# Light attention phase: ordering of the scalar engine's evacuation of the second projection unit against the score matmuls of the same trip

A Trainium2 kernel in raw Bass, reviewed for correctness before it was run.

## The reference

~~~python
import numpy as np
import jax
import jax.numpy as jnp
def _softmax(x, axis=-1):
    return jax.nn.softmax(x, axis=axis)
def _gelu(x):
    return jax.nn.gelu(x, approximate=True)
def _silu(x):
    return jax.nn.silu(x)
def _sigmoid(x):
    return jax.nn.sigmoid(x)
def _layernorm(x, axis=-1, eps=1e-05):
    m = jnp.mean(x, axis=axis, keepdims=True)
    v = jnp.var(x, axis=axis, keepdims=True)
    return (x - m) / jnp.sqrt(v + eps)
def _scatter_add(tgt, idx, src, axis=0):
    return tgt.at[idx].add(src)
def _segment_sum(src, seg, n):
    return jax.ops.segment_sum(src, seg, n)
kernel_name = 'mk_seq_preln_d1_jaxref_r2_08388b'
def setup_inputs(seed: int=0):
    np.random.seed(seed)
    _w = jnp.asarray
    def _L0_attn_setup():
        import jax, jax.numpy as jnp
        import numpy as np
        BATCH, L, D_MODEL, STATE_DIM = (8, 1024, 512, 64)
        DT = 0.1
        key = jax.random.key(seed)
        k1, k2, k3 = jax.random.split(key, 3)
        x = jax.random.normal(k1, (BATCH, L, D_MODEL), dtype=jnp.float32)
        log_A = jnp.zeros((D_MODEL, STATE_DIM), dtype=jnp.float32)
        B_param = jax.random.normal(k2, (D_MODEL, STATE_DIM), dtype=jnp.float32) * 0.01
        C = jax.random.normal(k3, (D_MODEL, STATE_DIM), dtype=jnp.float32) * 0.01
        D = jnp.ones((D_MODEL,), dtype=jnp.float32)
        return {'x': x, 'log_A': log_A, 'B_param': B_param, 'C': C, 'D': D}
    _L0_attn_in = _L0_attn_setup()
    def _L0_ffn_setup():
        import jax, jax.numpy as jnp
        import numpy as np
        DIM = 512
        HEADS = 8
        DH = 64
        HDH = HEADS * DH
        SEQ = 4096
        BATCH = 2
        WIN = 64
        N_ITERS = 50
        EPS = 1.0
        NQ = 512
        NKV = 1024
        FETCH_K = 9.0 / 8.0
        def rmsnorm(x, g):
            n = jnp.maximum(jnp.sqrt(jnp.sum(x * x, axis=-1, keepdims=True)), 1e-12)
            return x / n * DIM ** 0.5 * g
        def layernorm(x, g, b):
            m = jnp.mean(x, axis=-1, keepdims=True)
            v = jnp.mean((x - m) ** 2, axis=-1, keepdims=True)
            return (x - m) / jnp.sqrt(v + 1e-05) * g + b
        def coor_descent(s, k_eff):
            logk = jnp.log(jnp.float32(k_eff))
            def body(carry, _):
                a, b = carry
                sb = (s + b) / EPS
                a = EPS * (logk - jax.nn.logsumexp(sb, axis=-1, keepdims=True))
                b = -jax.nn.relu(s + a)
                return ((a, b), None)
            init = (jnp.zeros_like(s[..., :1]), -s)
            (a, b), _ = jax.lax.scan(body, init, None, length=N_ITERS)
            return jnp.exp((s + a + b) / EPS)
        def route(x, routing_token, num_tokens, k_eff):
            s = jnp.einsum('bnd,rd->brn', x, routing_token)[:, 0]
            scores = coor_descent(s, k_eff)
            sel_scores, sel_idx = jax.lax.top_k(scores, num_tokens)
            sel_scores = sel_scores + jax.lax.stop_gradient(1.0 - sel_scores)
            return (sel_scores, sel_idx)
        def light_attn(x, ln_g, ln_b, w_qkv, w_out):
            b, n, _ = x.shape
            xn = layernorm(x, ln_g, ln_b)
            q, k, v = jnp.split(xn @ w_qkv, 3, axis=-1)
            def towin(t):
                return t.reshape(b, n // WIN, WIN, HEADS, DH).transpose(0, 3, 1, 2, 4)
            q, k, v = (towin(q), towin(k), towin(v))
            def around(t):
                pad = jnp.pad(t, ((0, 0), (0, 0), (1, 1), (0, 0), (0, 0)))
                return jnp.concatenate([pad[:, :, :-2], pad[:, :, 1:-1], pad[:, :, 2:]], axis=3)
            kk, vv = (around(k), around(v))
            nw = n // WIN
            wvalid = jnp.pad(jnp.ones((nw,), bool), (1, 1))
            kmask = jnp.concatenate([jnp.repeat(wvalid[:-2, None], WIN, 1), jnp.repeat(wvalid[1:-1, None], WIN, 1), jnp.repeat(wvalid[2:, None], WIN, 1)], axis=1)
            sim = jnp.einsum('bhnwd,bhnWd->bhnwW', q * DH ** (-0.5), kk)
            sim = jnp.where(kmask[None, None, :, None, :], sim, -jnp.finfo(sim.dtype).max)
            attn = jax.nn.softmax(sim, axis=-1)
            o = jnp.einsum('bhnwW,bhnWd->bhnwd', attn, vv)
            o = o.transpose(0, 2, 3, 1, 4).reshape(b, n, HDH)
            return o @ w_out
        def heavy_attn(xq, ctx, scores_kv, rms_g, w_q, w_kv, null_kv, w_out):
            b = xq.shape[0]
            xq = rmsnorm(xq, rms_g)
            ctx = rmsnorm(ctx, rms_g)
            q = (xq @ w_q).reshape(b, -1, HEADS, DH).transpose(0, 2, 1, 3)
            kv = jnp.einsum('bni,ihd->bhnd', ctx, w_kv)
            k, v = (kv[..., :DH], kv[..., DH:])
            v = v * scores_kv[:, None, :, None]
            nk = jnp.broadcast_to(null_kv[0][None, :, None, :], (b, HEADS, 1, DH))
            nv = jnp.broadcast_to(null_kv[1][None, :, None, :], (b, HEADS, 1, DH))
            k = jnp.concatenate([nk, k], axis=2)
            v = jnp.concatenate([nv, v], axis=2)
            sim = jnp.einsum('bhqd,bhkd->bhqk', q * DH ** (-0.5), k)
            attn = jax.nn.softmax(sim, axis=-1)
            o = jnp.einsum('bhqk,bhkd->bhqd', attn, v)
            o = o.transpose(0, 2, 1, 3).reshape(b, -1, HDH)
            return o @ w_out
        def forward(x, ln_g, ln_b, w_qkv_l, w_out_l, null_q, rt_q, rt_kv, rms_g, w_q_h, w_kv_h, null_kv, w_out_h):
            light = light_attn(x, ln_g, ln_b, w_qkv_l, w_out_l)
            sq, iq = route(x, rt_q, NQ, min(NQ * FETCH_K, SEQ))
            skv, ikv = route(x, rt_kv, NKV, min(NKV * FETCH_K, SEQ))
            batch_idx = jnp.arange(x.shape[0])[:, None]
            xq = x[batch_idx, iq]
            xkv = x[batch_idx, ikv]
            routed_out = heavy_attn(xq, xkv, skv, rms_g, w_q_h, w_kv_h, null_kv, w_out_h)
            routed_out = routed_out * sq[..., None]
            out = jnp.broadcast_to(null_q, x.shape)
            out = out.at[batch_idx, iq].set(routed_out)
            return light + out
        key = jax.random.key(seed)
        ks = jax.random.split(key, 10)
        p = lambda i, shape: jax.random.normal(ks[i], shape, jnp.float32) * 0.02
        return dict(x=jax.random.normal(ks[0], (BATCH, SEQ, DIM), jnp.float32), ln_g=jnp.ones((DIM,), jnp.float32), ln_b=jnp.zeros((DIM,), jnp.float32), w_qkv_l=p(1, (DIM, 3 * HDH)), w_out_l=p(2, (HDH, DIM)), null_q=jax.random.normal(ks[3], (DIM,), jnp.float32), rt_q=jax.random.normal(ks[4], (1, DIM), jnp.float32), rt_kv=jax.random.normal(ks[5], (1, DIM), jnp.float32), rms_g=jnp.ones((DIM,), jnp.float32), w_q_h=p(6, (DIM, HDH)), w_kv_h=p(7, (DIM, HEADS, 2 * DH)), null_kv=jax.random.normal(ks[8], (2, HEADS, DH), jnp.float32), w_out_h=p(9, (HDH, DIM)))
    _L0_ffn_in = _L0_ffn_setup()
    _d = {'L0_attn_x': _L0_attn_in['x'], 'L0_attn_log_A': _L0_attn_in['log_A'], 'L0_attn_B_param': _L0_attn_in['B_param'], 'L0_attn_C': _L0_attn_in['C'], 'L0_attn_D': _L0_attn_in['D'], 'L0_ffn_ln_g': _L0_ffn_in['ln_g'], 'L0_ffn_ln_b': _L0_ffn_in['ln_b'], 'L0_ffn_w_qkv_l': _L0_ffn_in['w_qkv_l'], 'L0_ffn_w_out_l': _L0_ffn_in['w_out_l'], 'L0_ffn_null_q': _L0_ffn_in['null_q'], 'L0_ffn_rt_q': _L0_ffn_in['rt_q'], 'L0_ffn_rt_kv': _L0_ffn_in['rt_kv'], 'L0_ffn_rms_g': _L0_ffn_in['rms_g'], 'L0_ffn_w_q_h': _L0_ffn_in['w_q_h'], 'L0_ffn_w_kv_h': _L0_ffn_in['w_kv_h'], 'L0_ffn_null_kv': _L0_ffn_in['null_kv'], 'L0_ffn_w_out_h': _L0_ffn_in['w_out_h']}
    _x0 = _d['L0_attn_x']
    _d['L0_attn_x'] = jax.random.normal(jax.random.fold_in(jax.random.key(seed), 1), (8, 2048, 512), dtype=_x0.dtype)
    del _x0
    return _d
def reference(L0_attn_x, L0_attn_log_A, L0_attn_B_param, L0_attn_C, L0_attn_D, L0_ffn_ln_g, L0_ffn_ln_b, L0_ffn_w_qkv_l, L0_ffn_w_out_l, L0_ffn_null_q, L0_ffn_rt_q, L0_ffn_rt_kv, L0_ffn_rms_g, L0_ffn_w_q_h, L0_ffn_w_kv_h, L0_ffn_null_kv, L0_ffn_w_out_h):
    def _L0_attn_ref(x, log_A, B_param, C, D):
        import jax, jax.numpy as jnp
        import numpy as np
        BATCH, L, D_MODEL, STATE_DIM = (8, 1024, 512, 64)
        DT = 0.1
        batch, seq_len, d_model = x.shape
        A = -jnp.exp(log_A)
        A_bar = jnp.exp(DT * A)
        B_bar = (A_bar - 1.0) / A * B_param
        t = jnp.arange(seq_len, dtype=x.dtype)
        powers = jnp.exp(jnp.log(A_bar)[:, :, None] * t)
        K = jnp.einsum('dn,dnl->dl', C * B_bar, powers)
        x_t = jnp.swapaxes(x, 1, 2)
        fft_size = 2 * seq_len
        K_fft = jnp.fft.rfft(K, n=fft_size, axis=-1)
        x_fft = jnp.fft.rfft(x_t, n=fft_size, axis=-1)
        y = jnp.fft.irfft(K_fft[None] * x_fft, n=fft_size, axis=-1)[:, :, :seq_len]
        y = y + D[:, None] * x_t
        return jnp.swapaxes(y, 1, 2)
    def _L0_ffn_ref(x, ln_g, ln_b, w_qkv_l, w_out_l, null_q, rt_q, rt_kv, rms_g, w_q_h, w_kv_h, null_kv, w_out_h):
        import jax, jax.numpy as jnp
        import numpy as np
        DIM = 512
        HEADS = 8
        DH = 64
        HDH = HEADS * DH
        SEQ = 4096
        BATCH = 2
        WIN = 64
        N_ITERS = 50
        EPS = 1.0
        NQ = 512
        NKV = 1024
        FETCH_K = 9.0 / 8.0
        def rmsnorm(x, g):
            n = jnp.maximum(jnp.sqrt(jnp.sum(x * x, axis=-1, keepdims=True)), 1e-12)
            return x / n * DIM ** 0.5 * g
        def layernorm(x, g, b):
            m = jnp.mean(x, axis=-1, keepdims=True)
            v = jnp.mean((x - m) ** 2, axis=-1, keepdims=True)
            return (x - m) / jnp.sqrt(v + 1e-05) * g + b
        def coor_descent(s, k_eff):
            logk = jnp.log(jnp.float32(k_eff))
            def body(carry, _):
                a, b = carry
                sb = (s + b) / EPS
                a = EPS * (logk - jax.nn.logsumexp(sb, axis=-1, keepdims=True))
                b = -jax.nn.relu(s + a)
                return ((a, b), None)
            init = (jnp.zeros_like(s[..., :1]), -s)
            (a, b), _ = jax.lax.scan(body, init, None, length=N_ITERS)
            return jnp.exp((s + a + b) / EPS)
        def route(x, routing_token, num_tokens, k_eff):
            s = jnp.einsum('bnd,rd->brn', x, routing_token)[:, 0]
            scores = coor_descent(s, k_eff)
            sel_scores, sel_idx = jax.lax.top_k(scores, num_tokens)
            sel_scores = sel_scores + jax.lax.stop_gradient(1.0 - sel_scores)
            return (sel_scores, sel_idx)
        def light_attn(x, ln_g, ln_b, w_qkv, w_out):
            b, n, _ = x.shape
            xn = layernorm(x, ln_g, ln_b)
            q, k, v = jnp.split(xn @ w_qkv, 3, axis=-1)
            def towin(t):
                return t.reshape(b, n // WIN, WIN, HEADS, DH).transpose(0, 3, 1, 2, 4)
            q, k, v = (towin(q), towin(k), towin(v))
            def around(t):
                pad = jnp.pad(t, ((0, 0), (0, 0), (1, 1), (0, 0), (0, 0)))
                return jnp.concatenate([pad[:, :, :-2], pad[:, :, 1:-1], pad[:, :, 2:]], axis=3)
            kk, vv = (around(k), around(v))
            nw = n // WIN
            wvalid = jnp.pad(jnp.ones((nw,), bool), (1, 1))
            kmask = jnp.concatenate([jnp.repeat(wvalid[:-2, None], WIN, 1), jnp.repeat(wvalid[1:-1, None], WIN, 1), jnp.repeat(wvalid[2:, None], WIN, 1)], axis=1)
            sim = jnp.einsum('bhnwd,bhnWd->bhnwW', q * DH ** (-0.5), kk)
            sim = jnp.where(kmask[None, None, :, None, :], sim, -jnp.finfo(sim.dtype).max)
            attn = jax.nn.softmax(sim, axis=-1)
            o = jnp.einsum('bhnwW,bhnWd->bhnwd', attn, vv)
            o = o.transpose(0, 2, 3, 1, 4).reshape(b, n, HDH)
            return o @ w_out
        def heavy_attn(xq, ctx, scores_kv, rms_g, w_q, w_kv, null_kv, w_out):
            b = xq.shape[0]
            xq = rmsnorm(xq, rms_g)
            ctx = rmsnorm(ctx, rms_g)
            q = (xq @ w_q).reshape(b, -1, HEADS, DH).transpose(0, 2, 1, 3)
            kv = jnp.einsum('bni,ihd->bhnd', ctx, w_kv)
            k, v = (kv[..., :DH], kv[..., DH:])
            v = v * scores_kv[:, None, :, None]
            nk = jnp.broadcast_to(null_kv[0][None, :, None, :], (b, HEADS, 1, DH))
            nv = jnp.broadcast_to(null_kv[1][None, :, None, :], (b, HEADS, 1, DH))
            k = jnp.concatenate([nk, k], axis=2)
            v = jnp.concatenate([nv, v], axis=2)
            sim = jnp.einsum('bhqd,bhkd->bhqk', q * DH ** (-0.5), k)
            attn = jax.nn.softmax(sim, axis=-1)
            o = jnp.einsum('bhqk,bhkd->bhqd', attn, v)
            o = o.transpose(0, 2, 1, 3).reshape(b, -1, HDH)
            return o @ w_out
        def forward(x, ln_g, ln_b, w_qkv_l, w_out_l, null_q, rt_q, rt_kv, rms_g, w_q_h, w_kv_h, null_kv, w_out_h):
            light = light_attn(x, ln_g, ln_b, w_qkv_l, w_out_l)
            sq, iq = route(x, rt_q, NQ, min(NQ * FETCH_K, SEQ))
            skv, ikv = route(x, rt_kv, NKV, min(NKV * FETCH_K, SEQ))
            batch_idx = jnp.arange(x.shape[0])[:, None]
            xq = x[batch_idx, iq]
            xkv = x[batch_idx, ikv]
            routed_out = heavy_attn(xq, xkv, skv, rms_g, w_q_h, w_kv_h, null_kv, w_out_h)
            routed_out = routed_out * sq[..., None]
            out = jnp.broadcast_to(null_q, x.shape)
            out = out.at[batch_idx, iq].set(routed_out)
            return light + out
        return forward(x, ln_g, ln_b, w_qkv_l, w_out_l, null_q, rt_q, rt_kv, rms_g, w_q_h, w_kv_h, null_kv, w_out_h)
    x = L0_attn_x
    x = x + _L0_attn_ref(_layernorm(x, axis=-1), L0_attn_log_A, L0_attn_B_param, L0_attn_C, L0_attn_D)
    x = x + _L0_ffn_ref(_layernorm(x, axis=-1), L0_ffn_ln_g, L0_ffn_ln_b, L0_ffn_w_qkv_l, L0_ffn_w_out_l, L0_ffn_null_q, L0_ffn_rt_q, L0_ffn_rt_kv, L0_ffn_rms_g, L0_ffn_w_q_h, L0_ffn_w_kv_h, L0_ffn_null_kv, L0_ffn_w_out_h)
    return x
_drawn_inputs = setup_inputs
def setup_inputs(seed=0):
    import zlib
    import numpy as np
    out = dict(_drawn_inputs(seed))
    spreads = {'L0_attn_log_A': (0.0, 0.8),
     'L0_attn_D': (1.0, 0.2),
     'L0_ffn_ln_g': (1.0, 0.6),
     'L0_ffn_ln_b': (0.0, 0.8),
     'L0_ffn_rms_g': (1.0, 0.6)}
    factors = {'L0_attn_B_param': 8.0,
     'L0_attn_C': 8.0,
     'L0_ffn_w_qkv_l': 4.854,
     'L0_ffn_w_out_l': 4.631,
     'L0_ffn_rt_kv': 8.0,
     'L0_ffn_w_q_h': 8.0,
     'L0_ffn_w_kv_h': 8.0,
     'L0_ffn_null_kv': 8.0,
     'L0_ffn_w_out_h': 8.0}
    for name, (base, spread) in spreads.items():
        noise = np.random.default_rng([zlib.crc32(name.encode()), seed]).standard_normal(out[name].shape)
        drawn = base * np.exp(spread * noise) if base else spread * noise
        out[name] = jnp.asarray(drawn.astype(out[name].dtype))
    for name, factor in factors.items():
        out[name] = (out[name] * factor).astype(out[name].dtype)
    return out
~~~

## The kernel before

This version failed with a data race:

~~~text
RaceCondition: Single-core race (core 0)
WRITE(l_k_t) without proper synchronization with prior op READ(l_k_t) which is PE instruction #2675, but this WRITE is only synchronized with PE instructions through #2674.
Prior Instruction I-6016 :  PE Matmult out=[dt.float32@l_ps_s_set:[[2048, 64], [1, 192]]] in=[dt.float32@l_k_t_set+448:[[4096, 64], [1, 192]], dt.float32@l_q_t_set:[[2048, 64], [1, 64]]] start_tensor_calc=True stop_tensor_calc=True tile_size=(64, 64) tile_position=(0, 0) 
Current Instruction I-12149 : ACT Activation wait:S[l_u2_made]>=9 out=[dt.float32@l_k_t_set:[[4096, 128], [1, 512]]] in=[dt.float32@l_ps_a_set:[[512, 128], [1, 512]], dt.float32@w_bias_k_set:[[4, 128], [1, 1]], 1, 0] func=ActivationFunctionType.Identity  update:S[l_u2_kept]++1
~~~

Parts that the change does not touch are left out, as marked.

~~~python
from contextlib import ExitStack
import numpy as np
import concourse.bass as bass
import concourse.mybir as mybir
F32 = mybir.dt.float32
I32 = mybir.dt.int32
U32 = mybir.dt.uint32
BF16 = mybir.dt.bfloat16
F32R = mybir.dt.float32r
ALU = mybir.AluOpType
ACT = mybir.ActivationFunctionType
AX_X = mybir.AxisListType.X
P = 128
BATCH, SEQ, DIM, STATE = 8, 2048, 512, 64
HEADS, DH = 8, 64
HDH = HEADS * DH
QKV = 3 * HDH
WIN = 64
PAIRS = HEADS // 2
CHUNK = P
NCH = SEQ // CHUNK
TILES = BATCH * NCH
KC = DIM // P
DT = 0.1
EPS = 1e-5
N_ITERS = 50
NQ, NKV = 512, 1024
K_EFF_Q, K_EFF_KV = 576.0, 1152.0
CPAIRS = DIM // 2
SUB = 16
SPAIRS = SUB // 2
NSUB = DIM // SUB
SUBS_PER_GROUP = P // SUB
KPAD = 2 * CHUNK - 1
def open_tensors(nc, ctx, dtype=F32):
    def sb(name, shape, dt=dtype):
        return ctx.enter_context(nc.sbuf_tensor(name, shape, dt))
    def ps(name, shape, dt=dtype):
        return ctx.enter_context(nc.psum_tensor(name, shape, dt))
    def sem(name):
        return ctx.enter_context(nc.semaphore(name))
# ... lines 42 to 207 left out
FINISH_STEPS = 11
# ... lines 209 to 230 left out
def conv_phase(nc, x, keep, kpad, x2, first_group, first_in, new_sem, spent):
    COLS = NCH * BATCH
    x2_v = x2.rearrange("b (c p) d -> c p b d", p=P)
    groups = DIM // P
    BANKS = (0, 2, 1, 3)
    with ExitStack() as ctx:
# ... lines 237 to 272 left out
        with nc.Block() as block:
            @block.sync
            def _(sp):
# ... lines 276 to 287 left out
                for g in range(1, groups):
                    for k in range(4):
                        store_quarter(g - 1, k)
                        if k >= 1 and g + 1 < groups:
                            load_quarter(g + 1, k - 1)
                    if g + 1 < groups:
# ... lines 294 to 299 left out
            def _(v):
                HALF = SUB // 2
# ... lines 302 to 452 left out
def light_weights_phase(nc, ln_g, ln_b, w_qkv, w_out, null_q, rt_q, rt_kv, w, spent):
    with ExitStack() as ctx:
# ... lines 455 to 466 left out
        BIAS, ROW = 1, 2
        G_Q, QKV_LO = 1, 1 + KC
        BIAS_KEPT, WIDE, OUT_LO, ROW_KEPT = range(QKV_LO + 1, QKV_LO + 5)
# ... lines 470 to 538 left out
RING = 8
AHEAD = 8
GT = 4
GROUP = GT * P
# ... lines 543 to 547 left out
def light_phase(nc, x2, out, w, keep, s_all):
    x2_t = x2.rearrange("b (c p) d -> (b c) p d", p=P)
    out_t = out.rearrange("b (c p) d -> (b c) p d", p=P)
    with ExitStack() as ctx:
# ... lines 552 to 596 left out
        ZEROED = 5
        ident = keep["ident"]
        LO, HI = slice(0, WIN), slice(WIN, P)
        SIDE, MAIN, BOTH = slice(0, WIN), slice(WIN, WIN + P), slice(0, WIN + P)
# ... lines 601 to 606 left out
        def key_runs(j, win):
# ... lines 608 to 616 left out
            return [(WIN, at, P), (0, (at + P) % end, WIN)]
        def units(j):
            r = (j + 1) % GT
            if r == 0:
# ... lines 621 to 637 left out
        with nc.Block() as block:
# ... lines 639 to 657 left out
                        sp.dma_start(xin[:, j % AHEAD, :], x2_t[g + AHEAD]).then_inc(x_in[j % AHEAD], 16)
                steps(sp, body)
                for i in range(2):
                    sp.wait_ge(res_out[i], 16 * TILES // 2)
            @block.tensor
            def _(pe):
                def transpose_x(g, j):
                    wait(pe, x_normed, g + 1)
                    if isinstance(g, int) and g < 12:
                        wait(pe, xt_kept, g)
                    for k in range(KC):
                        last = nc.tensor.transpose(ps_c[:, k * P:(k + 1) * P], xn[:, k * P:(k + 1) * P],
                                                   ident[:, :])
                    last.then_inc(xt_made, 1)
                def unit(bank, what, made):
                    kind, n, group = what
                    tokens = slice(group % 2 * GROUP, (group % 2 + 1) * GROUP)
                    for k in range(KC):
                        if kind == "v":
                            mine = slice(tokens.start + n * P, tokens.start + (n + 1) * P)
                            left = xt_hi[:, k, mine], xt_lo[:, k, mine]
                            right = w["qkv_hi"][:, k, 2 * HDH:QKV], w["qkv_lo"][:, k, 2 * HDH:QKV]
                        else:
                            at = (HDH if kind == "k" else 0) + n * P
                            left = w["qkv_hi"][:, k, at:at + P], w["qkv_lo"][:, k, at:at + P]
                            right = xt_hi[:, k, tokens], xt_lo[:, k, tokens]
                        last = product(nc, bank[:, :], left, right, k == 0, k == KC - 1)
                    last.then_inc(made, 1)
                def first_unit(g, j):
                    if isinstance(g, int) and g < 12:
                        wait(pe, u1_kept, g - 4)
                    unit(ps_b, units(j)[0], u1_made)
                def scores_ready(g, j):
                    wait(pe, exp_made, 2 * (g - 7))
                    wait(pe, u1_kept, done(g - 3 if (j + 1) % GT == 0 else g - 4))
                    wait(pe, u2_kept, done(g - 3))
                    wait(pe, u3_kept, done(g - 3))
                def scores(j):
                    t = (j - 7) % NCH
                    for pair in range(PAIRS):
                        for h, win in ((0, 0), (1, 1), (0, 1), (1, 0)):
                            rows = slice(h * DH, (h + 1) * DH)
                            for col, key, n in key_runs(t, win):
                                last = nc.tensor.matmul(
                                    ps_s[win * WIN:(win + 1) * WIN, h, pair, col:col + n],
                                    q_t[rows, pair, t % GT * P + win * WIN:t % GT * P + (win + 1) * WIN],
                                    k_t[rows, pair, key:key + n], start=True, stop=True)
                    last.then_inc(s_made, 1)
                def turn_main(bank, j, h, made):
                    for pair in range(PAIRS):
                        last = nc.tensor.transpose(bank[:, pair * P:(pair + 1) * P], prob[j % 2][:, h, pair, MAIN],
                                                   ident[:, :])
                    last.then_inc(made, 1)
                def turn_side(j):
                    for n in range(HEADS):
                        side, cols = prob[j % 2][:, n // PAIRS, n % PAIRS, SIDE], slice(n * WIN, (n + 1) * WIN)
                        if j != NCH - 1:
                            last = nc.tensor.matmul(ps_c[LO, cols], side, ident[:, HI], start=True, stop=True)
                        if j != 0:
                            last = nc.tensor.matmul(ps_c[HI, cols], side, ident[:, LO], start=True, stop=True)
                    last.then_inc(side_made, 1)
                def attend(j):
                    for keys, probs in ((val[:, j % RING], pt_main), (val_side[:, j % 2], pt_side)):
                        for n in range(HEADS):
                            h, pair = n % 2, n // 2
                            last = nc.tensor.matmul(ps_d[h * DH:(h + 1) * DH, pair * P:(pair + 1) * P],
                                                    keys[:, n * DH:(n + 1) * DH], probs[:, h, pair, :],
                                                    start=(probs is pt_main and pair == 0),
                                                    stop=(probs is pt_side and pair == PAIRS - 1), skip_group_check=True)
                    last.then_inc(o_made, 1)
                pe.wait_ge(zeroed, ZEROED)
                transpose_x(0, 0)
                def body(g, j, live):
                    if live(4):
                        wait(pe, main0_kept, g - 8)
                        first_unit(g, j)
                    if live(10):
                        wait(pe, o_kept, g - 9)
                        wait(pe, xt_kept, done(g + 1))
                        for k in range(KC):
                            last = product(nc, ps_c[:, :], (at_hi[:, k, :], at_lo[:, k, :]),
                                           (w["out_hi"][:, k, :], w["out_lo"][:, k, :]), k == 0, k == KC - 1)
                        last.then_inc(out_made, 1)
                    if live(3):
                        wait(pe, main1_kept, g - 8)
                        wait(pe, xt_kept, done(g + 1))
                        if live(7):
                            scores_ready(g, j)
                        unit(ps_a, units(j)[1], u2_made)
                    elif live(7):
                        scores_ready(g, j)
                    if live(7):
                        scores(j)
                    if live(9):
                        t = (j - 9) % NCH
                        wait(pe, main0_kept, g - 8)
                        wait(pe, main1_kept, g - 8)
                        wait(pe, side_kept, g - 8)
                        wait(pe, u3_kept, done(g - 3))
                        wait(pe, side_in[(j - 9) % 2], (g - j) * 16 + 32 * ((j - 9) // 2 + 1))
                        attend(t)
                    if live(8):
                        t = (j - 8) % NCH
                        wait(pe, p_normed, 2 * (g - 7))
                        wait(pe, res_made, g - 9)
                        turn_side(t)
                        wait(pe, u1_kept, done(g - 3))
                        turn_main(ps_b, t, 0, main0_made)
                        wait(pe, u2_kept, done(g - 2))
                        turn_main(ps_a, t, 1, main1_made)
                    if live(3):
                        wait(pe, o_kept, g - 8)
                        unit(ps_d, units(j)[2], u3_made)
                    if live(-1):
                        wait(pe, side_kept, g - 7)
                        transpose_x(g + 1, j + 1)
                steps(pe, body)
            def unit_target(what):
                kind, n, group = what
                if kind == "v":
                    return val[:, (group * GT + n) % RING, :]
                if kind == "k":
                    return k_t[:, n, group % 2 * GROUP:(group % 2 + 1) * GROUP]
                return q_t[:, n, :]
            @block.scalar
            def _(act):
                def layernorms(g, j, stats):
                    one = columns(g, 1)
                    wait(act, stats_made, stats)
                    wait(act, dot_step, 2 * g)
                    nc.scalar.activation(x2n[:, :], xin[:, j % AHEAD, :], ACT.Identity,
                                         scale=keep["rstd2"][:, one], bias=keep["shift2"][:, one])
                    nc.scalar.activation(xn[:, :], xin[:, j % AHEAD, :], ACT.Identity,
                                         scale=keep["rstd23"][:, one], bias=keep["shift23"][:, one]).then_inc(x_normed, 1)
                def keep_xt(g, j):
                    wait(act, xt_made, g + 1)
                    nc.scalar.activation(xt_hi[:, :, j % RING * P:(j % RING + 1) * P],
                                         ps_c[:, :].rearrange("p (k t) -> p k t", k=KC), ACT.Identity).then_inc(xt_hi_kept, 1)
                def roots(done):
                    wait(act, square_made, done)
                    nc.scalar.activation(root[:, :, :], square[:, :, :], ACT.Sqrt).then_inc(root_made, GT)
                def keep_unit(bank, what, kept):
                    if what[0] == "v":
                        nc.scalar.activation(unit_target(what), bank[:, :], ACT.Identity).then_inc(kept, 1)
                    else:
                        nc.scalar.activation(unit_target(what), bank[:, :], ACT.Identity,
                                             bias=w["bias_" + what[0]][:, what[1]:what[1] + 1]).then_inc(kept, 1)
                act.wait_ge(zeroed, ZEROED)
                roots(GT)
                layernorms(0, 0, GT)
                keep_xt(0, 0)
                def exps(g, t, h):
                    wait(act, max_made, 2 * (g - 7) + h + 1)
                    for rows, cols in windows_of(t):
                        for pair in range(PAIRS):
                            last = nc.scalar.activation(
                                prob[t % 2][rows, h, pair, cols], ps_s[rows, h, pair, cols], ACT.Exp,
                                bias=neg_max[rows, t % 2, h, pair:pair + 1],
                                accum_out=total[rows, t % 2, h, pair:pair + 1])
                    last.then_inc(exp_made, 1)
                def body(g, j, live):
                    if live(-1):
                        layernorms(g + 1, (j + 1) % NCH, (g - j) + GT * ((j + 1) // GT + 1))
                    if live(3):
                        wait(act, u2_made, g - 2)
                        if units(j)[1][0] == "q" and live(7):
                            wait(act, s_made, g - 6)
                        keep_unit(ps_a, units(j)[1], u2_kept)
                    if live(9):
                        wait(act, o_made, g - 8)
                        nc.scalar.activation(at_hi[:, :, :].rearrange("p k t -> p (k t)"), ps_d[:, :],
                                             ACT.Identity).then_inc(o_hi_kept, 1)
                    if live(7):
                        exps(g, (j - 7) % NCH, 0)
                    if live(8):
                        wait(act, main1_made, g - 7)
                        nc.scalar.activation(pt_main[:, 1, :, :].rearrange("p a q -> p (a q)"), ps_a[:, :],
                                             ACT.Identity).then_inc(main1_kept, 1)
                    if live(7):
                        exps(g, (j - 7) % NCH, 1)
                    if live(-1):
                        keep_xt(g + 1, j + 1)
                    if j % GT == 0 and live(-7):
                        roots((g - j) + GT * ((j + 4) // GT + 1))
                steps(act, body)
            @block.vector
            def _(v):
                for buf in prob:
                    nc.vector.memset(buf[:, :, :, :].rearrange("p h a n -> p (h a n)"), 0.0).then_inc(zeroed, 1)
                nc.vector.memset(dots[:, :, :].rearrange("p r n -> p (r n)"), 0.0).then_inc(zeroed, 1)
                nc.vector.memset(pt_side[:, :, :, :].rearrange("p h a q -> p (h a q)"), 0.0).then_inc(zeroed, 1)
                nc.vector.memset(val_side[:, :, :].rearrange("p r n -> p (r n)"), 0.0).then_inc(zeroed, 1)
                v.wait_ge(zeroed, ZEROED)
                def keep_xt_lo(g, j):
                    mine = slice(j % RING * P, (j % RING + 1) * P)
                    wait(v, xt_hi_kept, g + 1)
                    nc.vector.tensor_tensor(xt_lo[:, :, mine], ps_c[:, :].rearrange("p (k t) -> p k t", k=KC),
                                            xt_hi[:, :, mine].bitcast(F32), ALU.subtract).then_inc(xt_kept, 1)
                def keep_unit(bank, what, kept):
                    if what[0] == "v":
                        nc.vector.tensor_copy(unit_target(what), bank[:, :]).then_inc(kept, 1)
                    else:
                        nc.vector.tensor_scalar(unit_target(what), bank[:, :], w["bias_" + what[0]][:, what[1]:what[1] + 1],
                                                None, ALU.add).then_inc(kept, 1)
                def tile_stats(t, j, passes):
                    wait(v, x_in[j % AHEAD], passes)
                    nc.vector.bn_stats(bn[:, j // GT % 2, j % GT, :], xin[:, j % AHEAD, :]).then_inc(bn_made, 1)
                def stat_chain(at):
                    done = 0
                    def step(ins):
                        nonlocal done
                        done += 1
                        ins.then_inc(stat_step, 1)
                        v.wait_ge(stat_step, at + done)
                    return step
                def squares(first, j, at):
                    step, halves, mean = stat_chain(at), bn[:, j // GT % 2], keep["mean2"][:, columns(first, GT)]
                    wait(v, bn_made, first + GT)
                    step(nc.vector.tensor_tensor(mean, halves[:, :, 1], halves[:, :, 4], ALU.add))
                    step(nc.vector.tensor_tensor(dev[:, :], halves[:, :, 1], halves[:, :, 4], ALU.subtract))
                    step(nc.vector.tensor_scalar(mean, mean, 0.5, None, ALU.mult))
                    step(nc.vector.scalar_tensor_tensor(out=dev[:, :], in0=dev[:, :], scalar=0.25, in1=dev[:, :],
                                                        op0=ALU.mult, op1=ALU.mult))
                    step(nc.vector.tensor_tensor(var[:, :], halves[:, :, 2], halves[:, :, 5], ALU.add))
                    step(nc.vector.scalar_tensor_tensor(out=var[:, :], in0=var[:, :], scalar=1.0 / DIM, in1=dev[:, :],
                                                        op0=ALU.mult, op1=ALU.add))
                    step(nc.vector.tensor_scalar(square[:, 0, :], var[:, :], EPS, None, ALU.add))
                    step(nc.vector.reciprocal(dev[:, :], square[:, 0, :]))
                    step(nc.vector.tensor_tensor(var[:, :], var[:, :], dev[:, :], ALU.mult))
                    step(nc.vector.tensor_scalar(square[:, 1, :], var[:, :], EPS, None, ALU.add))
                    nc.vector.tensor_scalar(square[:, 2, :], var[:, :], float(DIM), 1e-24, ALU.mult,
                                            ALU.max).then_inc(square_made, GT)
                def divisors(first, j, at, roots_done):
                    step, one = stat_chain(at + 10), columns(first, GT)
                    wait(v, root_made, roots_done)
                    step(nc.vector.reciprocal(root[:, :, :], root[:, :, :]))
                    step(nc.vector.tensor_tensor(newton[:, :, :], root[:, :, :], root[:, :, :], ALU.mult))
                    step(nc.vector.tensor_tensor(newton[:, :, :], newton[:, :, :], square[:, :, :], ALU.mult))
                    step(nc.vector.tensor_scalar(newton[:, :, :], newton[:, :, :], -0.5, 1.5, ALU.mult, ALU.add))
                    step(nc.vector.tensor_tensor(root[:, :, :], root[:, :, :], newton[:, :, :], ALU.mult))
                    nc.vector.tensor_copy(keep["rstd2"][:, one], root[:, 0, :])
                    nc.vector.tensor_tensor(keep["rstd23"][:, one], root[:, 0, :], root[:, 1, :], ALU.mult)
                    nc.vector.scalar_tensor_tensor(out=keep["rms_scale"][:, one], in0=root[:, 2, :],
                                                   scalar=float(np.float32(DIM ** 0.5)), in1=root[:, 0, :],
                                                   op0=ALU.mult, op1=ALU.mult)
                    step(nc.vector.scalar_tensor_tensor(out=keep["shift2"][:, one], in0=keep["mean2"][:, one], scalar=-1.0,
                                                        in1=root[:, 0, :], op0=ALU.mult, op1=ALU.mult))
                    nc.vector.tensor_tensor(keep["shift23"][:, one], keep["shift2"][:, one], root[:, 1, :],
                                            ALU.mult).then_inc(stats_made, GT)
                STAT_STEPS = 16
                def chain_at(g, j, tiles):
                    return (g - j) * (STAT_STEPS // GT) + (j + tiles) // GT * STAT_STEPS
                def routing_dots(g, j):
                    wait(v, x_normed, g + 1)
                    for r in range(2):
                        wait(v, dot_step, 2 * g + r)
                        nc.vector.tensor_tensor_reduce(dot_out[:, :], x2n[:, :], w["rt"][:, r], 1.0, 0.0,
                                                       ALU.mult, ALU.add, dots[:, r, j:j + 1]).then_inc(dot_step, 1)
                    if j == NCH - 1:
                        first = g - j
                        at = slice(first, first + NCH) if isinstance(g, int) else bass.ds(first, NCH)
                        wait(v, dot_step, 2 * g + 2)
                        nc.vector.tensor_copy(s_all[:, :, at], dots[:, :, :])
                for t in range(7):
                    tile_stats(t, t, 16)
                squares(0, 0, 0)
                divisors(0, 0, 0, GT)
                keep_xt_lo(0, 0)
                routing_dots(0, 0)
                def keep_side(j):
                    for rows, at, cut in ((LO, slice(WIN, P), j == NCH - 1), (HI, slice(0, WIN), j == 0)):
                        to = pt_side[rows, :, :, at]
                        if cut:
                            last = nc.vector.memset(to, 0.0)
                        else:
                            last = nc.vector.tensor_copy(to, ps_c[rows, :].rearrange("p (h a q) -> p h a q", h=2, q=WIN))
                    last.then_inc(side_kept, 1)
                def body(g, j, live):
                    first_query = units(j)[0][:2] == ("q", 0)
                    if live(4) and not first_query:
                        wait(v, u1_made, g - 3)
                        keep_unit(ps_b, units(j)[0], u1_kept)
                    if live(10):
                        wait(v, out_made, g - 9)
                        wait(v, x_plus, g - 9)
                        wait(v, res_out[j % 2], (g - j) * 8 + 16 * ((j - 10) // 2))
                        nc.vector.tensor_tensor(res[:, j % 2, :], ps_c[:, :], xres[:, j % 2, :], ALU.add).then_inc(res_made, 1)
                    if live(7):
                        t = (j - 7) % NCH
                        wait(v, s_made, g - 6)
                        for h in range(2):
                            for rows, cols in windows_of(t):
                                last = nc.vector.tensor_reduce(neg_max[rows, t % 2, h, :], ps_s[rows, h, :, cols], AX_X, ALU.max,
                                                               negate=True)
                            last.then_inc(max_made, 1)
                    if live(4) and first_query:
                        wait(v, u1_made, g - 3)
                        keep_unit(ps_b, units(j)[0], u1_kept)
                    if live(9):
                        wait(v, o_hi_kept, g - 8)
                        nc.vector.tensor_tensor(at_lo[:, :, :].rearrange("p k t -> p (k t)"), ps_d[:, :],
                                                at_hi[:, :, :].bitcast(F32).rearrange("p k t -> p (k t)"),
                                                ALU.subtract).then_inc(o_kept, 1)
                    if live(8):
                        wait(v, side_made, g - 7)
                        keep_side((j - 8) % NCH)
                        wait(v, main0_made, g - 7)
                        nc.vector.tensor_copy(pt_main[:, 0, :, :].rearrange("p a q -> p (a q)"),
                                              ps_b[:, :]).then_inc(main0_kept, 1)
                    if j % GT == 1 and live(-6):
                        divisors(g + 3, j + 3, chain_at(g, j, 3), (g - j) + GT * ((j + 3) // GT + 1))
                    if live(3):
                        wait(v, u3_made, g - 2)
                        keep_unit(ps_d, units(j)[2], u3_kept)
                    if live(7):
                        wait(v, exp_made, 2 * (g - 6))
                        nc.vector.reciprocal(inv[:, t % 2], total[:, t % 2]).then_inc(inv_made, 1)
                    if live(-1):
                        keep_xt_lo(g + 1, j + 1)
                        routing_dots(g + 1, (j + 1) % NCH)
                    if live(-7):
                        tile_stats(g + 7, (j + 7) % NCH, (g - j) * 2 + 16 * ((j + 7) // AHEAD + 1))
                        if j % GT == 0:
                            squares(g + 4, (j + 4) % NCH, chain_at(g, j, 4))
                steps(v, body)
            @block.gpsimd
            def _(pool):
                pool.wait_ge(zeroed, ZEROED)
                def body(g, j, live):
                    if live(9):
                        at = (j - 9) % 2
# ... lines 989 to 998 left out
ROUTES = 2
ROWS = ROUTES * BATCH
QB, KVB = NQ // P, NKV // P
BIG_BIT = 30
def heavy_weights(nc, ctx, rms_g, w_q, w_kv, null_kv, w_out, null_q, w):
# ... lines 1004 to 1011 left out
    LOADS = 8
# ... lines 1013 to 1052 left out
def routing_phase(nc, s_all, keep, lists, weights):
    COLS = ROWS * NCH
    HI = max(QB, KVB)
    PARTS = 2 + 3 * 3
    with ExitStack() as ctx:
# ... lines 1058 to 1109 left out
        SCORES_TURNED, MAX_TURNED, MAX_SPREAD, MASKS_TURNED, TIES_COUNTED, PLACES_COUNTED = range(1, 7)
        MAX_MADE, MAX_WIDE, MASKS_MADE, TIES_IN, CHOSEN_IN, WHAT_MADE = range(1, 7)
# ... lines 1112 to 1117 left out
        MADE = 12
        ITER_STEPS = 2 * ROUTES
        BIT_STEPS = 4 * ROUTES
        LOG_K = [float(np.float32(np.log(np.float32(k)))) for k in (K_EFF_Q, K_EFF_KV)]
# ... lines 1122 to 1376 left out
def heavy_phase(nc, x2, out, w, keep, lists, shared):
    out_rows = out.rearrange("b n d -> (b n) d")
    x2_rows = x2.rearrange("b n d -> (b n) d")
    GROUPS = 1 + NKV // (GT * P)
    ROWT = GT * GROUPS
    KVG = GROUPS - 1
    KT = NKV // P
    SLOTS = 4
    STEPS = QB * HEADS
    LAST = BATCH * QB - 1
    HALF = KT // 2
    with ExitStack() as ctx:
# ... lines 1389 to 1441 left out
        with nc.Block() as block:
# ... lines 1443 to 1488 left out
            def _(pe):
# ... lines 1490 to 1549 left out
                def attend(b, pair, half):
                    qt, k = pair // PAIRS, pair % PAIRS
                    pe.wait_ge((pt_kept_dve, pt_kept_act)[half], b * STEPS + 2 * pair + 2)
                    if k == 0 and half == 0:
                        wait(pe, o_read, b * QB + qt)
                    for n in range(half * HALF, (half + 1) * HALF):
# ... lines 1556 to 1580 left out
                def sequence(b, before, after):
                    pe.wait_ge(xt_kept, b * ROWT + GT)
                    for a in range(PAIRS):
                        if a == 1 and before:
                            project_out(b - 1, QB - 1)
                        if a == 3:
# ... lines 1587 to 1589 left out
                    for g in range(1, GROUPS):
# ... lines 1591 to 1599 left out
                        for t in range(GT):
                            if t == 2 and g + 1 < GROUPS:
                                for n in range((g + 1) * GT, (g + 2) * GT):
                                    turn_rows(b, n)
                            if t == 3 and g + 1 == GROUPS:
                                scores(b, 0)
                            pe.wait_ge(lo_kept, b * ROWT + g * GT + t + 1)
                            project_v(b, g, t)
                    scores(b, 1)
                    for i in range(STEPS + 2):
                        if i < STEPS:
                            turn_probs(b, i)
                        if i + 2 < STEPS:
                            scores(b, i + 2)
                        elif i < STEPS and after:
                            for n in range(2):
                                turn_rows(b + 1, (i + 2 - STEPS) * 2 + n)
                        if i % HEADS == 0 and i > 0:
                            turn_null(b, i // HEADS - 1)
                        if i >= 2:
                            attend(b, (i - 2) // 2, i % 2)
                        if i % HEADS == 1 and i > HEADS:
                            turn_inv(b, i // HEADS - 1)
                        if i % HEADS == 2 and i > HEADS:
                            project_out(b, i // HEADS - 1)
                for n in range(GT):
# ... lines 1626 to 1629 left out
            def _(act):
# ... lines 1631 to 1657 left out
                def sequence(b, before, after):
# ... lines 1659 to 1663 left out
                    for g in range(1, GROUPS):
                        for a in range(PAIRS):
                            keep_hi(b, g * 8 - 4 + a, k2, slice((g - 1) * GT * P, g * GT * P), a)
                        for t in range(GT):
                            if t == 2 and g + 1 < GROUPS:
                                for n in range((g + 1) * GT, (g + 2) * GT):
                                    keep_rows(b, n)
                            if t == 3 and g + 1 == GROUPS:
                                exponential(b, 0)
                            act.wait_ge(projected, b * 20 + g * 8 + t + 1)
                            nc.scalar.activation(val[:, (g - 1) * GT + t, :], bank(t), ACT.Identity,
                                                 scale=entry("factor", b, g * GT + t)).then_inc(v_kept, 1)
                    for i in range(STEPS):
# ... lines 1677 to 1681 left out
                        nc.scalar.activation(probs_t[i % 4][:, HALF:, :], ps_t[1][:, :, :],
                                             ACT.Identity).then_inc(pt_kept_act, 1)
                        if i >= STEPS - 2 and after:
                            for n in range(2):
                                keep_rows(b + 1, (i + 2 - STEPS) * 2 + n)
                        if i % HEADS == HEADS - 2:
                            qt = i // HEADS
                            act.wait_ge(gap_made, b * QB + qt + 1)
                            nc.scalar.activation(null_exp[:, qt % 2, :], null_gap[:, qt % 2, :], ACT.Exp).then_inc(null_exp_made, 1)
                        if i % HEADS == 0 and i > 0:
                            keep_null(b, i // HEADS - 1)
                    keep_null(b, QB - 1)
# ... lines 1694 to 1697 left out
            def _(v):
# ... lines 1699 to 1743 left out
                def sequence(b, before, after):
# ... lines 1745 to 1748 left out
                    for a in range(PAIRS):
                        if a == 2 and before:
                            keep_result(b - 1, QB - 1)
                        if a == 3:
# ... lines 1753 to 1771 left out
                    for i in range(STEPS + 2):
                        if i < STEPS:
# ... lines 1774 to 1776 left out
                            nc.vector.tensor_copy(probs_t[i % 4][:, 0:HALF, :], ps_t[0][:, :, :]).then_inc(pt_kept_dve, 1)
                        if i % HEADS == 2 and i > HEADS:
                            divide(b, i // HEADS - 1)
                        if i + 2 < STEPS:
                            maximum(b, i + 2)
                        if after and STEPS - HEADS <= i < STEPS - HEADS + GT:
                            normalise(b + 1, i + HEADS - STEPS)
                        if after and STEPS - 2 <= i < STEPS:
                            for n in range(2):
                                keep_rows_lo(b + 1, (i + 2 - STEPS) * 2 + n)
                        qt = i // HEADS
                        if i % HEADS == HEADS - 3 and i < STEPS:
                            v.wait_ge(max_made, b * STEPS + i + 3)
                            nc.vector.tensor_tensor(null_gap[:, qt % 2, :], neg_max[:, qt % 2, :], neg_null[:, qt, :],
                                                    ALU.subtract).then_inc(gap_made, 1)
                        if i % HEADS == HEADS - 1 and i < STEPS:
                            v.wait_ge(null_exp_made, b * QB + qt + 1)
                            v.wait_ge(exp_made, b * STEPS + i + 1)
# ... lines 1795 to 1797 left out
                            nc.vector.reciprocal(inv[:, qt % 2, :], inv[:, qt % 2, :]).then_inc(inv_step, 1)
                        if i % HEADS == 1 and i > HEADS:
                            add_null(b, qt - 1)
                        if i % HEADS == 3 and i > HEADS:
                            keep_result(b, qt - 1)
                for n in range(GT):
# ... lines 1804 to 1809 left out
def ssm_then_routed_attention(nc, x, log_A, B_param, C, D, ln_g, ln_b, w_qkv, w_out, null_q, rt_q, rt_kv,
                              rms_g, w_q_h, w_kv_h, null_kv, w_out_h, out):
    kpad = nc.dram_tensor("taps_padded", (DIM, KPAD), F32, kind="Internal").ap()
    x2 = nc.dram_tensor("x2", (BATCH, SEQ, DIM), F32, kind="Internal").ap()
    with ExitStack() as whole:
        sb, _, _ = open_tensors(nc, whole)
        keep = {"ident": sb("ident", [P, P]), "steps": sb("steps", [P, P + 1])}
        with ExitStack() as convolution:
# ... lines 1818 to 1822 left out
            first_in = convolution.enter_context(nc.semaphore("cx_in0"))
# ... lines 1824 to 1846 left out
_INS = ["L0_attn_x", "L0_attn_log_A", "L0_attn_B_param", "L0_attn_C", "L0_attn_D", "L0_ffn_ln_g", "L0_ffn_ln_b",
        "L0_ffn_w_qkv_l", "L0_ffn_w_out_l", "L0_ffn_null_q", "L0_ffn_rt_q", "L0_ffn_rt_kv", "L0_ffn_rms_g",
        "L0_ffn_w_q_h", "L0_ffn_w_kv_h", "L0_ffn_null_kv", "L0_ffn_w_out_h"]
_OUT = (BATCH, SEQ, DIM)
def kernel(**inputs):
# ... lines 1852 to 1857 left out
    for name in _INS:
        a = _np.ascontiguousarray(inputs[name])
        arrays[f"in_{name}_dram"] = a
        args.append(nc.dram_tensor(f"in_{name}_dram", a.shape, _mybir.dt.from_np(a.dtype), kind="ExternalInput").ap())
    args.append(nc.dram_tensor("out_dram", _OUT, _mybir.dt.float32, kind="ExternalOutput").ap())
# ... lines 1863 to 1865 left out
~~~

## The change

The windowed-attention phase is a hand-synchronised pipeline in which each trip projects three of the twelve q, k and v units of a four-tile group while scoring, normalising and attending older tiles. The scalar engine moves the second unit from `ps_a` into `q_t`, `k_t` or `val`. The change makes it wait for the trip's scores on the two trips of each group where that unit replaces data the scores still read: the first `k` unit and the `q` unit. On the other two trips it still evacuates without waiting, so projection and scores stay overlapped.

~~~diff
--- before.py
+++ after.py
@@ -819,9 +819,9 @@
                     if live(-1):
                         layernorms(g + 1, (j + 1) % NCH, (g - j) + GT * ((j + 1) // GT + 1))
                     if live(3):
                         wait(act, u2_made, g - 2)
-                        if units(j)[1][0] == "q" and live(7):
+                        if live(7) and (j + 1) % GT in (0, 3):
                             wait(act, s_made, g - 6)
                         keep_unit(ps_a, units(j)[1], u2_kept)
                     if live(9):
                         wait(act, o_made, g - 8)
~~~

## The check

The check is the build for the chip, then a run in the instruction-level simulator with its race detector on. The run must end, and the outputs must be finite and agree with the reference within bounds. The ways it can end:

A. it passes
B. a data race: two accesses to the same memory (SBUF, PSUM or DRAM) that nothing orders, a PSUM bank conflict among them
C. a semaphore race: a wait that different increments can meet, or an increment or clear that is not ordered with a wait and can change what the wait sees
D. deadlock or hang: instructions wait on each other for ever, whether the build finds the cycle, the simulator stops, or the run times out
E. NaN or inf turns up in an output or on the way
F. wrong values: finite, but they differ from the reference by more than the check allows
G. a read of memory that was never written or still holds another tile's data, or an access out of bounds
H. the build refuses the kernel: no space, an operand or instruction that the hardware rules do not allow, or a check of the builder such as low-precision accumulation
I. the chip stops the program with an error

## The review, before the run

**The reported race.** At trip g=11 the tensor engine issues `unit(ps_a, units(j)[1], u2_made)` and then `scores(j)` for tile 4. Window 0 of that tile reads `k_t` keys 448..639. The scalar engine, released by `u2_made >= 9`, writes the `k` unit n=0 of group 2 into columns 0..511 of `k_t`. Columns 448..511 overlap.

**Is the new wait strong enough?** `s_made` rises once per trip, on the last score matmul, and reaches 1 at trip 7. Trip g therefore gives g-6. `wait(act, s_made, g - 6)` covers every score matmul of the same trip, since matmuls complete in order (the Trainium skill, "TensorE: Matmul & The Clock Gate").

**Are residues 0 and 3 enough?** The `units` table is partly hidden, so it is inferred.
- Group G's units run from u2 of trip 4G+3 to u1 of trip 4G+7.
- `k_t` holds two groups, so group G overwrites group G-2. The last reader of G-2 is tile 4(G-1), scored at trip 4G+3, which has residue 0.
- At residues 1 and 2 the scored tiles read only group G-1 keys. The scalar engine has also already passed the trip 4G+3 wait.
- `q_t` has one slot. Its old group is last read at trip 4G+6 (residue 3), where the new test keeps the wait that the old `"q"` test gave.
- `scores_ready` demands the same trip's `u1_kept` at residue 0, which places the last q unit there in u1. That leaves the other three q units at residue 3.

**The vector engine's writers.** u3 is kept after `wait(v, s_made, g - 6)` in the same trip. `first_query` delays the first q unit past that wait. The other u1 writes follow the previous trip's `s_made` wait in program order.

**`val`.** Tile 4G-6 is attended at trip 4G+3, and its second half serves the side read of tile 4G-5, attended at 4G+4. A v unit in u2 at residue 2 is issued at trip 4G+5, after both. The hidden side copies are covered by the `side_in` wait before `attend`.

**Deadlock.** At residue 0 the scores of trip g need:
- `exp_made` 2(g-7), plus `u2_kept` and `u3_kept` at g-3, all from trip g-1;
- `main1_kept` g-8 and `xt_kept` g+1, also from trip g-1;
- `u1_kept` g-3, written by the vector engine first thing in trip g, after a `u1_made` that the tensor engine issues earlier in that trip.

None of these needs the scalar engine's trip-g `u2_kept`. The first tensor wait on that value, `done(g - 2)` before `turn_main(ps_a, ...)`, comes after `scores`. No cycle forms.

**Ends of the run.** At trip 3 `live(7)` is false, so no score is awaited. The first new wait is trip 7, for `s_made >= 1`. The last u2 trip is 130 (j=2, residue 3), so the tail has no residue-0 u2 trip and no wait for an absent increment.

**PSUM.** `ps_a` is rewritten only after `u2_kept` or `main1_kept`. `ps_s` is rewritten after both exponentials, and its h halves lie in different banks, so maximum and exponential do not meet. `ps_d` alternates on `u3_kept` and `o_kept`. `ps_b` alternates on `u1_kept` and `main0_kept`. `ps_c` is guarded by `xt_kept`, `res_made` and `side_kept`.

**Other buffers.** Overwriting an `xt_hi` slot waits for a transpose issued after the last unit that reads it. `prob` reuse is ordered by `main1_made`. `total` is ordered by `max_made`, and `inv` through `side_made`.

**Numerics and build.** No arithmetic, shape or allocation changes. The same wait form is already used at residue 3.

**Least trusted place.** The failing run stopped at trip 11. The second use of the `val` ring, the batch boundary, the register-held trips and the later routing and heavy phases are not vouched for by that run, and parts of them are hidden.

Chances: A 0.80, B 0.09, C 0.01, D 0.03, E 0.01, F 0.03, G 0.01, H 0.01, I 0.01.

Forecast: A.

## The result

The version failed with a data race.

~~~text
PsumBankConflict: PSUM bank conflict (core 0): PE WRITE(l_ps_c) and the earlier DVE READ(l_ps_c) both use PSUM bank 6, partitions 0-31, and nothing orders them: the earlier instruction is DVE instruction #3215 and engine PE is only synchronized with DVE instructions through #3214. Two engines may not access one 2048-byte PSUM bank within the same 32-partition quadrant at the same time, reads included and whether or not their bytes overlap (here partitions 0-63 on DVE and 0-127 on PE): the bank is one single-ported RAM per partition and the hardware does not arbitrate. On trn2 the NEFF runs to completion and NRT reports TRAINIUM_NC_ERROR_TYPE_PSUM_COLLISION (NRT_EXEC_COMPLETED_WITH_ERR, code 1004), a colliding read can return corrupted data and a colliding Activation or DVE write is mostly dropped; measured for every pairing of a PE write, an Activation read or write and a DVE read or write in one block, clean across quadrants and across banks. Order the two with a semaphore wait, or put them on different banks. (neuron-cc's scheduler fences such pairs, in a pass concourse does not run; Tile serializes the accesses to each PSUM bank.)
Prior Instruction I-15663 : DVE TensorCopy wait:S[l_side_made]>=124 out=[dt.float32@l_pt_side_set+64:[[1024, 64], [128, 8], [1, 64]]] in=[dt.float32@l_ps_c_set:[[512, 64], [1, 512]]] 
Current Instruction I-11620 :  PE Matmult wait:S[l_xt_kept]>=128 out=[dt.float32@l_ps_c_set:[[512, 128], [1, 512]]] in=[dt.float32r@w_out_hi_set:[[2048, 128], [1, 512]], dt.float32r@l_at_hi_set:[[512, 128], [1, 128]]] start_tensor_calc=True stop_tensor_calc=False tile_size=(128, 128) tile_position=(0, 0) 
Prior Instruction Traceback:
  File 
~~~

## The repair

A later version passed the same check. Against the failing version:

~~~diff
--- before.py
+++ after.py
@@ -728,18 +728,20 @@
                 pe.wait_ge(zeroed, ZEROED)
                 transpose_x(0, 0)
                 def body(g, j, live):
                     if live(4):
                         wait(pe, main0_kept, g - 8)
                         first_unit(g, j)
                     if live(10):
                         wait(pe, o_kept, g - 9)
                         wait(pe, xt_kept, done(g + 1))
+                        if not live(0):
+                            wait(pe, side_kept, done(g - 8))
                         for k in range(KC):
                             last = product(nc, ps_c[:, :], (at_hi[:, k, :], at_lo[:, k, :]),
                                            (w["out_hi"][:, k, :], w["out_lo"][:, k, :]), k == 0, k == KC - 1)
                         last.then_inc(out_made, 1)
                     if live(3):
                         wait(pe, main1_kept, g - 8)
                         wait(pe, xt_kept, done(g + 1))
                         if live(7):
                             scores_ready(g, j)
~~~

## Why

**The lines at fault.** The output projection in the tensor engine's body writes bank `ps_c` behind two waits:

- `wait(pe, o_kept, g - 9)`
- `wait(pe, xt_kept, done(g + 1))`

Neither names the vector engine's `keep_side`, which reads `ps_c` in the previous trip.

**Why it holds in the steady state.** The order comes through a third user of the bank. At the end of trip g-1 the tensor engine runs `wait(pe, side_kept, g - 7)`, which is g-8 in terms of trip g, and then `transpose_x(g + 1, j + 1)`. `xt_kept` reaches g+1 only after that transpose has been evacuated. Waiting for it therefore implies that `keep_side` of trip g-1 has finished.

**Why it fails at the end.** Both the transpose and its `side_kept` wait stand under `live(-1)`. There are `TILES` = 8 × 16 = 128 tiles, so the last transpose, of tile 127, is issued in trip 126. From trip 128 on, `done(g + 1)` is clamped, as `wait:S[l_xt_kept]>=128` in the message shows. The wait is already met and orders nothing new.

Trips 128 to 131 are still covered by another wait. Under `live(4)`, `wait(pe, main0_kept, g - 8)` stands before the projection. The vector engine makes that increment in trip g-1, after `keep_side`. At trip 132, g-4 is 128, so `live(4)` is false and that cover goes too.

**The message counted out.**

- The vector copy waits for `side_made` >= 124. The code says `wait(v, side_made, g - 7)`, so it belongs to trip 131.
- It reads partitions 0-63 of `ps_c` and writes `pt_side` at offset 64. It is the first (`LO`) copy of `keep_side`.
- In the vector body at trip 131, the instruction just before that copy is the `at_lo` subtraction, which brings `o_kept` to 123.
- At trip 132 the tensor engine waits for `o_kept` g-9 = 123. It is then ordered through that subtraction and no further: "only synchronized with DVE instructions through #3214", against copy #3215.

`keep_side` runs up to trip 135, so the same arithmetic leaves the projections of trips 133 to 136 open as well. The run stopped at the first.

**The repair.** `if not live(0): wait(pe, side_kept, done(g - 8))` restores the missing edge in exactly the trips that have no transpose behind them. `keep_side` of trip g-1 brings `side_kept` to g-8. At trip 137 the clamp keeps the wait at 128, the total number of increments.

It is a real order, not a silencing of the check: the write now follows the read. It closes no cycle. `keep_side` of trip g-1 needs `side_made` from the tensor engine's trip g-1, which is earlier in tensor order. In trips 128 to 131 the new wait repeats what `main0_kept` already gives.

**What has nothing to do with it.** The changed line `if live(7) and (j + 1) % GT in (0, 3):` delays the scalar engine's evacuation of `ps_a`. It touches neither `ps_c` nor `side_kept`. The lines behind this fault are the same before and after the change. The earlier version's run stopped at the `k_t` write of trip 11 (`u2_made` >= 9 with `g - 2`), so it had not come this far. The `k_t` report did not return in the later version, which keeps the changed line and passes.

**Not settled.** `live`, `done` and `steps` are not printed. Their meaning is inferred from their uses and from the clamped 128. The traceback is cut off.

## On a chip

Yes, it can do harm: only eight transposes and waits that do not cover this read of `ps_c` stand between `turn_side` and the next projection, so the overlap is possible, though no chip run is shown. The Trainium skill's page "PSUM — Partial Sum Buffer" says that a TensorE write and a VectorE access in one bank and quadrant at once raise `PSUM_COLLISION` and that colliding reads return wrong data. By the code, a projection that lands before the copy would also put output values into `pt_side` in place of side probabilities.

## The review in hindsight

The step that went wrong is the PSUM line: "`ps_c` is guarded by `xt_kept`, `res_made` and `side_kept`." It lists semaphores without asking which of them stands before each write of the bank, and in which trips. `ps_c` has three writers on the tensor engine: `transpose_x`, `turn_side` and the projection. The projection has no `side_kept` wait of its own and borrows one through the transpose.

The paragraph "Ends of the run" counted the tail only for the `u2` trips and the `s_made` wait that the changed line governs. It did not ask whether the other guards survive the drain.

The printed code would have shown the gap. `wait(pe, side_kept, g - 7)` stands under `live(-1)`, while the projection stands under `live(10)` and waits for `done(g + 1)`, a value that cannot grow past 128 tiles. Setting g = 132 leaves `o_kept` >= 123 as the only wait that still moves, and in the vector body that increment precedes `keep_side`.

The work on the `k_t` race itself was right: residues 0 and 3 and the strength of `s_made` fit the runs, in which that race did not return. The remark that the failing run had stopped at trip 11 and vouched for nothing later was also right, but it named the `val` ring and the register-held trips, not the drain.

## What to carry to other kernels

In a hand-synchronised software pipeline, check every buffer's guards again for the trips in which the early stages have stopped. A wait whose target is clamped to the total orders nothing that comes after its semaphore's last increment, and an order borrowed through another stage disappears with that stage. For a PSUM bank with several writers, list for each write the last earlier access by each other engine and the wait that covers it, with numbers for the first drained trip and for each trip where another stage falls silent. When an earlier run stopped at a race near the start, treat everything after that point as unchecked.
